# A change to a kernel

A Trainium2 kernel in raw Bass. Each change is traced through the code before it is run; then its result is given, and at the end why.

## The inputs

From the reference program:

~~~python
kernel_name = 'mk_adaln_d2_jaxref_r8_9b3cc8'
~~~

The reference program's inputs, by name, type and shape:

~~~text
L0_attn_x: float32 [4, 1024, 128]
L0_attn_Wq: float32 [128, 128]
L0_attn_Wk: float32 [128, 128]
L0_attn_Wv: float32 [256, 128]
L0_attn_Wg: float32 [256, 128]
L0_attn_Wo: float32 [128, 256]
L0_attn_gnorm_w: float32 [64]
L0_ffn_Wm: float32 [128, 128]
L0_ffn_bm: float32 [128]
L0_ffn_expert_emb: float32 [16, 16]
L0_ffn_W1: float32 [16, 16, 64]
L0_ffn_b1: float32 [16, 64]
L0_ffn_W2: float32 [16, 64, 16]
L0_ffn_b2: float32 [16, 16]
L0_ffn_Wo: float32 [128, 128]
L0_ffn_bo: float32 [128]
L0_c: float32 [4, 128]
L0_wmod: float32 [128, 768]
L1_attn_Q: float32 [64, 128, 16]
L1_attn_K: float32 [64, 128, 16]
L1_attn_V: float32 [64, 128, 16]
L1_attn_W: float32 [128, 64, 16]
L1_ffn_w_gate: float32 [352, 128]
L1_ffn_w_up: float32 [352, 128]
L1_ffn_w_down: float32 [128, 352]
L1_c: float32 [4, 128]
L1_wmod: float32 [128, 768]
~~~

## The kernel

This version passes the check below. Parts that the changes do not touch are left out, as marked.

~~~python
from contextlib import ExitStack
import concourse.bass as bass
from concourse import mybir
F32 = mybir.dt.float32
BF16 = mybir.dt.bfloat16
U32 = mybir.dt.uint32
ALU = mybir.AluOpType
ACT = mybir.ActivationFunctionType
AX_X = mybir.AxisListType.X
ds = bass.ds
B, T, D = 4, 1024, 128
P = 128
TB = T // P
NT = B * TB
GT = 4
GW = GT * P
NG = TB // GT
EPS = 1e-5
RH, RK, RV = 4, 32, 64
RVW = RH * RV
GH, HD, NE, NI = 8, 16, 16, 64
EP = NE // 2
HW = NE * HD // 2
X_PART = (0, 0, 1, 1, 0, 2)
W_PART = (0, 1, 0, 1, 2, 0)
KX = len(X_PART) * HD
KST = KX + 3
AH, AD = 16, 64
AP = AH // 2
FI = 352
FC = (128, 128, 96)
QB = 16
ROUND = 0.5 * 1.5 * 2.0 ** 23
BELOW_HALF = 1.0 - 2.0 ** -23
BIG = 1e30
ONE = 1
def columns(*items):
    at, where = 0, {}
    for name, width in items:
        where[name] = (at, width)
        at += width
    return where, at
CONSTS, CW = columns(("ident", P), ("chunk_decay", 1), ("gnorm", 1), ("causal", P), ("rank", NE), ("pick", 2 * 32),
                     ("b2", 2), ("bm", 1))
R_CONSTS, RCW = columns(("cos", T), ("sin", T), ("decay_mask", RH * P), ("q_decay", P), ("k_decay", P),
                        ("head_block", RVW))
def freed(base, k, ring):
    return base + max(k - ring + 1, 0)
def block_model_kernel(nc, io, out, stop=4):
    ctx = ExitStack()
    with ctx:
        def sem(name):
            return ctx.enter_context(nc.semaphore(name))
        def sems(prefix, names):
            return {n: sem(prefix + n) for n in names.split()}
        def sb(name, shape, dt=F32):
            return ctx.enter_context(nc.sbuf_tensor(name, shape, dt))
        banks = ctx.enter_context(nc.psum_tensor("banks", [P, 8, 512], F32))
# ... lines 59 to 68 left out
        eps = sb("eps", [P, TB])
        eps_sum = sb("eps_sum", [P, RH])
        ARENA = 43500
        arena = sb("arena", [P, ARENA])
        class Carver:
            def __init__(self, at=0):
                self.at = at
            def __call__(self, *dims, dt=F32):
# ... lines 77 to 89 left out
        def cst(name):
            at, width = CONSTS[name]
            return const[:, at:at + width]
        ident = cst("ident")
        ident16 = sb("ident16", [P, P], BF16)
        causal16 = sb("causal16", [P, P], BF16)
        carve = Carver()
        xn = carve(NG, GT, D)
        hT = carve(NG, GW)
        PHASE = carve.at
# ... lines 100 to 104 left out
        OVER = carve.at
# ... lines 106 to 138 left out
        carve3 = Carver(PHASE)
        w_qkv = carve3(3, D)
        w_z = carve3(AP, D)
        q_pair = carve3(T)
        k_pair = carve3(T)
        v_pair = carve3(TB, 2 * AD)
        probs = carve3(4, T)
        probsT = carve3(4, T)
        yT = carve3(AP, T)
        neg_max = carve3(2 * TB)
        denom = carve3(2 * TB)
        inv_den = carve3(2 * TB)
        carve4 = Carver(PHASE)
        FW = GT * FI
# ... lines 153 to 189 left out
        delta = carve(2, D)
        assert carve.at <= W1_AT, carve.at
        def rcst(name):
            at, width = R_CONSTS[name]
            return r_const[:, at:at + width]
        parts_dram = nc.dram_tensor("parts_dram", (2 * B, P, 3, GW), BF16).ap()
        wT_dram = nc.dram_tensor("wT_dram", (2 * B, P, GW), F32).ap()
        delta_g = sb("delta_g", [P, GT, D])
        loaded = sems("loaded_", "const mod x retention experts")
        setup = sems("setup_", "pool tanh twice silu wide mm evac cols abs sign rows wo")
# ... lines 200 to 210 left out
        a = sems("a_", "xn xnT hT w wz q k v q_sb k_sb v_sb s max exp inv norm pT even odd pv y z delta x bn mv")
# ... lines 212 to 217 left out
            def __init__(self, eng, chain_sem):
                self.eng, self.sem, self.base, self.k = eng, chain_sem, 0, 0
            def at(self, base):
                self.base, self.k = base, 0
            def link(self, ins):
                ins.then_inc(self.sem, 1)
                self.k += 1
                self.eng.wait_ge(self.sem, self.base + self.k)
        def bank(n):
            return banks[:, n, :]
        def apart(eng):
            eng.sem_inc(kept_apart, 1)
        def rstd_of_batch(pool, phase, b):
            n = phase * B + b
            cols = ds(b * TB, TB)
            pool.wait_ge(stats_ready, n + 1)
            apart(pool)
            pool.tensor_tensor(rstd[:, cols], meanvar[:, cols, 1], eps[:, :], ALU.add).then_inc(var_ready, 1)
            pool.wait_ge(var_ready, n + 1)
            apart(pool)
            pool.tensor_tensor(rstd[:, cols], rstd[:, cols], minus_half[:, :], ALU.pow).then_inc(rstd_ready, 1)
        def norm_group(dve, phase, sg, b, g):
            if g == 0:
                dve.wait_ge(rstd_ready, phase * B + b + 1)
            dve.wait_ge(sg["xnT"], ONE + freed(NG * b, g, NG))
            for k in range(GT):
                tile = b * TB + g * GT + k
                dve.tensor_scalar(xn[:, g, k, :], x[:, ds(tile, 1), :], meanvar[:, ds(tile, 1), 0],
                                  rstd[:, ds(tile, 1)], ALU.subtract, ALU.mult).then_inc(sg["xn"], 1)
        def transpose_group(pe, sg, b, g, to):
            for k in range(GT):
                pe.wait_ge(sg["xn"], ONE + TB * b + GT * g + k + 1)
                last = pe.transpose(bank(to)[:, k * P:(k + 1) * P], xn[:, g, k, :], ident)
            last.then_inc(sg["xnT"], 1)
        def modulate_group(act, sg, b, g, layer, shift, scale, frm):
            act.wait_ge(sg["xnT"], ONE + NG * b + g + 1)
            apart(act)
            act.activation(hT[:, g, :], bank(frm), ACT.Identity, scale=mod_cols[:, layer, scale, ds(b, 1)],
                           bias=mod_cols[:, layer, shift, ds(b, 1)]).then_inc(sg["hT"], 1)
        def keep_stats(dve, sg, b):
            dve.wait_ge(sg["mv"], ONE + TB * b + TB)
            apart(dve)
            dve.tensor_copy(meanvar[:, ds(TB * b, TB), :], tile_meanvar[:, :, :]).then_inc(stats_ready, 1)
        def update_tile(dve, sg, n, tile, gated, t):
            dve.wait_ge(sg["delta"], ONE + n + 1)
            dve.tensor_tensor(x[:, ds(tile, 1), :], x[:, ds(tile, 1), :], gated, ALU.add).then_inc(sg["x"], 1)
            dve.wait_ge(sg["x"], ONE + n + 1)
            apart(dve)
            dve.bn_stats(tile_stats[:, t, :], x[:, ds(tile, 1), :]).then_inc(sg["bn"], 1)
            dve.wait_ge(sg["bn"], ONE + n + 1)
            apart(dve)
            dve.bn_aggr(tile_meanvar[:, t, :], tile_stats[:, t, :]).then_inc(sg["mv"], 1)
        ROUTE_STEPS = 14
        def split(dve, to, rest, frm, done, base):
            chain = Chain(dve, done)
            chain.at(ONE + base)
            chain.link(dve.tensor_copy(to[:, 0, :], frm))
            chain.link(dve.tensor_tensor(rest, frm, to[:, 0, :], ALU.subtract))
            chain.link(dve.tensor_copy(to[:, 1, :], rest))
            chain.link(dve.tensor_tensor(to[:, 2, :], rest, to[:, 1, :], ALU.subtract))
        def route_group(dve, chain, b, g):
            def by(a):
                return a.rearrange("p (n e) -> p n e", e=NE)
            n = GT * GH
            R = {k: by(v[:, g, :]) for k, v in route.items()}
            m = {k: v[:, g, :] for k, v in small.items()}
            W = {k: v.unsqueeze(2).broadcast_to([P, n, NE]) for k, v in m.items()}
# ... lines 285 to 306 left out
        QUANT_STEPS = 9
        def quantise(dve, chain, to, frm, width):
            def by(v):
                return v.rearrange("p (n q) -> p n q", q=QB)
            def small(v):
                return v[:, 0:width // QB]
            def wide(v):
                return v[:, 0:width // QB].unsqueeze(2).broadcast_to([P, width // QB, QB])
# ... lines 315 to 324 left out
        def update_group(dve, sg, frm, n, b, g, layer, row, last=False):
            group = ds(TB * b + GT * g, GT)
            gates = mod_rows[:, ds(layer * B + b, 1), row, :].broadcast_to([P, GT, D])
            dve.tensor_tensor(delta_g[:, :, :], frm.rearrange("p (k d) -> p k d", k=GT), gates, ALU.mult).then_inc(sg["delta"], 1)
            dve.wait_ge(sg["delta"], ONE + n + 1)
            dve.tensor_tensor(x[:, group, :], x[:, group, :], delta_g[:, :, :], ALU.add).then_inc(sg["x"], 1)
            dve.wait_ge(sg["x"], ONE + n + 1)
            apart(dve)
            if last:
                return
            for k in range(GT):
                dve.bn_stats(tile_stats[:, GT * g + k, :], x[:, ds(TB * b + GT * g + k, 1), :]).then_inc(sg["bn"], 1)
            dve.wait_ge(sg["bn"], ONE + GT * n + GT)
            apart(dve)
            for k in range(GT):
                dve.bn_aggr(tile_meanvar[:, GT * g + k, :], tile_stats[:, GT * g + k, :]).then_inc(sg["mv"], 1)
            if g == NG - 1:
                keep_stats(dve, sg, b)
        PIECES_BEFORE = [sum(2 * (1 + k // GT) for k in range(i)) for i in range(TB + 1)]
        PIECES = PIECES_BEFORE[TB]
        def take_turned(eng, n, i, hh):
            done = a[("even", "odd")[hh]]
            for half in range(1 + i // GT):
                w = min(GW, (i + 1) * P - half * GW)
                eng.wait_ge(a["pT"], ONE + PIECES * n + PIECES_BEFORE[i] + 2 * half + hh + 1)
                if half == 0:
                    eng.wait_ge(a["pv"], ONE + freed(TB * n, i, 2))
                to = probsT[:, 2 * (i % 2) + hh, half * GW:half * GW + w]
                if hh == 0:
                    eng.tensor_copy(to, bank(4)[:, 0:w]).then_inc(done, 1)
                else:
                    eng.activation(to, bank(5)[:, 0:w], ACT.Copy).then_inc(done, 1)
        @block.sync
        def _(sp):
            sp.dma_start(const[:, :], io["const"]).then_inc(loaded["const"], 16)
            sp.dma_start(r_const, io["r_const"]).then_inc(loaded["const"], 16)
            sp.dma_start(cT, io["cT"]).then_inc(loaded["mod"], 16)
            sp.dma_start(wmod[:, 0, :], io["wmod0"]).then_inc(loaded["mod"], 16)
            sp.dma_start(wmod[:, 1, :], io["wmod1"]).then_inc(loaded["mod"], 16)
            for b in range(B):
                sp.dma_start(x[:, b * TB:(b + 1) * TB, :],
# ... lines 366 to 395 left out
                def widen(c2, c):
                    by_expert = wT_dram[ds(c, 1)].rearrange("o (n e) t -> e (o n) t", e=NE // 2)
                    for x8 in range(NE // 2):
                        sp.dma_start(w_wide[x8 * HD:(x8 + 1) * HD, c2, :, :],
                                     by_expert[x8:x8 + 1].broadcast_to([HD, 2 * GH, GW])).then_inc(e[f"wide{c2}"], 16)
# ... lines 401 to 409 left out
            if stop >= 3:
                sp.wait_ge(e["x"], ONE + NG * B)
                sp.dma_start(w_z, io["wz"]).then_inc(a["wz"], 16)
                with sp.Fori(0, B) as b:
                    with sp.Fori(0, AP) as p:
                        sp.wait_ge(a["v"], ONE + AP * b + p)
                        sp.dma_start(w_qkv, io["qkv"][ds(p, 1)].rearrange("o c n d -> (o c) n d")).then_inc(a["w"], 16)
            if stop >= 4:
                sp.wait_ge(f["zero"], ONE + 1)
                for n, name in enumerate(("w_gate", "w_up")):
                    full = 2 * P
                    sp.dma_start(w_raw[:, 3 * P * n:3 * P * n + full].rearrange("p (c k) -> p c k", c=2),
                                 io[name][0:full, :].rearrange("(c p) k -> p c k", p=P)).then_inc(f["w"], 16)
                    sp.dma_start(w_raw[0:FI - full, 3 * P * n + full:3 * P * (n + 1)], io[name][full:FI, :]).then_inc(f["w"], 16)
                sp.dma_start(w_raw[:, 6 * P:6 * P + FI], io["w_down"]).then_inc(f["w"], 16)
# ... lines 425 to 442 left out
        def _(pool):
# ... lines 444 to 446 left out
            pool.memset(eps[:, :], EPS).then_inc(setup["pool"], 1)
            pool.memset(eps_sum[:, :], EPS * RV).then_inc(setup["pool"], 1)
            pool.wait_ge(setup["pool"], 3)
# ... lines 450 to 488 left out
            if stop >= 3:
                with pool.Fori(0, B) as b:
                    rstd_of_batch(pool, 2, b)
                    with pool.Fori(0, AP) as p:
                        for i in range(TB):
                            for hh in range(2):
                                u = 2 * i + hh
                                n = (i + 1) * P
                                pool.wait_ge(a["inv"], ONE + 2 * TB * (AP * b + p) + u + 1)
                                row = probs[:, 2 * (i % 2) + hh, 0:n]
                                pool.tensor_tensor(row, row, inv_den[:, u:u + 1].broadcast_to([P, n]), ALU.mult).then_inc(a["norm"], 1)
            if stop >= 4:
                pool.wait_ge(a["x"], ONE + NG * B)
                pool.memset(w_raw, 0.0).then_inc(f["zero"], 1)
# ... lines 503 to 505 left out
        def _(act):
# ... lines 507 to 551 left out
            if stop >= 2:
# ... lines 553 to 569 left out
                with act.Fori(0, NG * B) as c:
# ... lines 571 to 577 left out
                    act.wait_ge(e["out"], ONE + c)
                    act.activation(combT, bank(6), ACT.Copy).then_inc(e["combT"], 1)
            if stop >= 3:
                with act.Fori(0, B) as b:
                    for g in range(NG):
                        modulate_group(act, a, b, g, 1, 0, 1, g)
                    with act.Fori(0, AP) as p:
                        n = AP * b + p
                        act.wait_ge(a["q"], ONE + n + 1)
                        act.activation(q_pair, banks[:, 0:2, :].rearrange("p n t -> p (n t)"), ACT.Copy, scale=1.0 / (2 * AD)).then_inc(a["q_sb"], 1)
                        act.wait_ge(a["v"], ONE + n + 1)
                        act.activation(v_pair.rearrange("p t v -> p (t v)"), banks[:, 4:6, :].rearrange("p n t -> p (n t)"), ACT.Copy).then_inc(a["v_sb"], 1)
                        for step in range(TB + 2):
                            if step < TB:
                                for hh in range(2):
                                    u = 2 * step + hh
                                    slot = 2 * (step % 2) + hh
                                    w = (step + 1) * P
                                    act.wait_ge(a["max"], ONE + 2 * TB * n + u + 1)
                                    act.wait_ge(a["pT"], ONE + PIECES * n + PIECES_BEFORE[max(step - 1, 0)])
                                    act.activation(probs[:, slot, 0:w], banks[:, 2 * hh:2 * hh + 2, :].rearrange("p n t -> p (n t)")[:, 0:w],
                                                   ACT.Exp, bias=neg_max[:, u:u + 1], accum_out=denom[:, u:u + 1]).then_inc(a["exp"], 1)
                            if 1 <= step <= TB:
                                take_turned(act, n, step - 1, 1)
                            if step in (GT + 1, TB + 1):
                                half = step // TB
                                act.wait_ge(a["pv"], ONE + TB * n + GT * half + GT)
                                if half == 0:
                                    act.wait_ge(a["z"], ONE + 2 * b)
                                apart(act)
                                act.activation(yT[:, ds(p, 1), half * GW:(half + 1) * GW].rearrange("p o t -> p (o t)"), bank(6 + half), ACT.Copy).then_inc(a["y"], 1)
            if stop >= 4:
                for n, (to, width) in enumerate(((gateT, 3 * P), (upT, 3 * P))):
                    act.wait_ge(f["wT"], ONE + n + 1)
                    act.activation(to, bank(n)[:, 0:width], ACT.Copy).then_inc(f["wT_sb"], 1)
                act.wait_ge(f["wT"], ONE + 3)
                act.activation(downT[:, 0:2, :], bank(2)[:, 0:2 * P].rearrange("p (c n) -> p c n", c=2), ACT.Copy).then_inc(f["wT_sb"], 1)
# ... lines 615 to 633 left out
        def _(pe):
# ... lines 635 to 743 left out
                def hidden_unit(cj, u):
                    pe.wait_ge(e["gelu"], ONE + 4 * cj + u + 1)
                    for n in range(2):
                        pair = 2 * u + n
                        last = pe.matmul(bank(2 * (u % 2) + n), w1_stack[0:KST, pair * P:(pair + 1) * P],
                                         stack_flat[0:KST, ds(cj, 1), :].rearrange("k o t -> k (o t)"), start=True, stop=True)
                    last.then_inc(e["hid"], 1)
                def outputs(cj, half):
                    pe.wait_ge(e["gelu"], ONE + 2 + 4 * cj + 2 * half + 2)
                    pe.wait_ge(e["z"], ONE + 2 * cj + half + 1)
                    for n in range(4):
                        last = pe.matmul(bank(4 + half)[32 * n:32 * n + 32, :], w2_pairs[:, 4 * half + n, :],
                                         hidden[:, 2 * half + n // 2, n % 2 * GW:(n % 2 + 1) * GW], start=True, stop=True)
                    last.then_inc(e["mm2"], 1)
                def head_group(cj, last=False):
                    for half in range(2):
                        if not (last and half):
                            for u in range(2):
                                hidden_unit(cj + half, (2 * (1 - half)) + u)
                        outputs(cj, half)
# ... lines 764 to 783 left out
                def chunk(c, c2, last=False):
                    with pe.Fori(0, GH - last) as j:
                        head_group(GH * c + j)
                    if last:
                        head_group(GH * c + GH - 1, last=True)
                    combine(c, c2)
# ... lines 790 to 794 left out
            if stop >= 3:
                pe.wait_ge(e["delta"], ONE + NG * B)
                pe.wait_ge(mask16, 2)
                with pe.Fori(0, B) as b:
                    for g in range(NG):
                        pe.wait_ge(a["delta"], ONE + NG * b)
                        transpose_group(pe, a, b, g, g)
                    with pe.Fori(0, AP) as p:
                        n = AP * b + p
                        pe.wait_ge(a["hT"], ONE + NG * b + NG)
                        pe.wait_ge(a["w"], ONE + 16 * n + 16)
                        pe.wait_ge(a["exp"], ONE + 2 * TB * n)
                        for m, done in enumerate(("q", "k")):
                            for g in range(NG):
                                last = pe.matmul(bank(2 * m + g), w_qkv[:, m, :], hT[:, g, :], start=True, stop=True)
                            last.then_inc(a[done], 1)
                        pe.wait_ge(a["even"], ONE + PIECES // 2 * n)
                        pe.wait_ge(a["odd"], ONE + PIECES // 2 * n)
                        for t in range(TB):
                            last = pe.matmul(bank(4 + t // GT)[:, t % GT * P:(t % GT + 1) * P], hT[:, t // GT, t % GT * P:(t % GT + 1) * P],
                                             w_qkv[:, 2, :], start=True, stop=True)
                        last.then_inc(a["v"], 1)
                        pe.wait_ge(a["q_sb"], ONE + n + 1)
                        pe.wait_ge(a["k_sb"], ONE + n + 1)
                        for step in range(TB + 2):
                            if step < TB:
                                i = step
                                for hh in range(2):
                                    head = slice(hh * AD, (hh + 1) * AD)
                                    if i:
                                        pe.wait_ge(a["exp"], ONE + 2 * TB * n + 2 * (i - 1) + hh + 1)
                                    for at in range(0, (i + 1) * P, GW):
                                        w = min(GW, (i + 1) * P - at)
                                        pe.matmul(bank(2 * hh + at // GW)[:, 0:w], q_pair[head, i * P:(i + 1) * P], k_pair[head, at:at + w],
                                                  start=True, stop=False, skip_group_check=True)
                                    diag = i * P % GW
                                    pe.matmul(bank(2 * hh + i // GT)[:, diag:diag + P], ident16[:, :], causal16[:, :], start=False, stop=True,
                                              skip_group_check=True).then_inc(a["s"], 1)
                            if 2 <= step:
                                i = step - 2
                                if i == 0:
                                    pe.wait_ge(a["v_sb"], ONE + n + 1)
                                if i % GT == 0:
                                    pe.wait_ge(a["y"], ONE + 2 * n)
                                pe.wait_ge(a["even"], ONE + PIECES // 2 * n + PIECES_BEFORE[i + 1] // 2)
                                pe.wait_ge(a["odd"], ONE + PIECES // 2 * n + PIECES_BEFORE[i + 1] // 2)
                                for kk in range(i + 1):
                                    for hh in range(2):
                                        last = pe.matmul(bank(6 + i // GT)[hh * AD:(hh + 1) * AD, i % GT * P:(i % GT + 1) * P],
                                                         v_pair[:, kk, hh * AD:(hh + 1) * AD], probsT[:, 2 * (i % 2) + hh, kk * P:(kk + 1) * P],
                                                         start=(kk == 0), stop=(kk == i), skip_group_check=True)
                                last.then_inc(a["pv"], 1)
                            if 1 <= step <= TB:
                                i = step - 1
                                for half in range(1 + i // GT):
                                    for hh in range(2):
                                        if half == 0:
                                            pe.wait_ge(a["norm"], ONE + 2 * TB * n + 2 * i + hh + 1)
                                        pe.wait_ge(a[("even", "odd")[hh]], ONE + PIECES // 2 * n + PIECES_BEFORE[i] // 2 + half)
                                        if i == 0:
                                            pe.wait_ge(a["v_sb"], ONE + n + 1)
                                        for kk in range(GT * half, min(GT * half + GT, i + 1)):
                                            last = pe.transpose(bank(4 + hh)[:, kk % GT * P:(kk % GT + 1) * P],
                                                                probs[:, 2 * (i % 2) + hh, kk * P:(kk + 1) * P], ident)
                                        last.then_inc(a["pT"], 1)
                    pe.wait_ge(a["wz"], ONE + 16)
                    pe.wait_ge(a["y"], ONE + 2 * AP * b + 2 * AP)
                    pe.wait_ge(a["exp"], ONE + 2 * TB * AP * b + 2 * TB * AP)
                    for t in range(TB):
                        for p in range(AP):
# ... lines 865 to 912 left out
        def _(dve):
# ... lines 914 to 1000 left out
                        dve.tensor_tensor(delta[:, t % 2, :], bank(0)[:, 0:D], mod_rows[:, ds(b, 1), 0, :].rearrange("p o d -> p (o d)"), ALU.mult).then_inc(r["delta"], 1)
# ... lines 1002 to 1031 left out
            if stop >= 3:
                dve.tensor_copy(ident16[:, :], ident).then_inc(mask16, 1)
                dve.tensor_copy(causal16[:, :], cst("causal")).then_inc(mask16, 1)
                with dve.Fori(0, B) as b:
                    for g in range(NG):
                        norm_group(dve, 2, a, b, g)
                    with dve.Fori(0, AP) as p:
                        n = AP * b + p
                        dve.wait_ge(a["k"], ONE + n + 1)
                        dve.tensor_copy(k_pair, banks[:, 2:4, :].rearrange("p n t -> p (n t)")).then_inc(a["k_sb"], 1)
                        for step in range(TB + 1):
                            if step < TB:
                                for hh in range(2):
                                    u = 2 * step + hh
                                    dve.wait_ge(a["s"], ONE + 2 * TB * n + u + 1)
                                    dve.wait_ge(a["exp"], ONE + 2 * TB * n)
                                    dve.tensor_reduce(neg_max[:, u:u + 1], banks[:, 2 * hh:2 * hh + 2, :].rearrange("p n t -> p (n t)")[:, 0:(step + 1) * P],
                                                      AX_X, ALU.max, negate=True).then_inc(a["max"], 1)
                            if step >= 1:
                                take_turned(dve, n, step - 1, 0)
                            if step < TB:
                                for hh in range(2):
                                    u = 2 * step + hh
                                    dve.wait_ge(a["exp"], ONE + 2 * TB * n + u + 1)
                                    dve.wait_ge(a["norm"], ONE + 2 * TB * n)
                                    dve.reciprocal(inv_den[:, u:u + 1], denom[:, u:u + 1]).then_inc(a["inv"], 1)
# ... lines 1058 to 1073 left out
                                              rstd[:, ds(tile, 1)], ALU.subtract, ALU.mult).then_inc(f["xn"], 1)
# ... lines 1075 to 1097 left out
def kernel(**inputs):
# ... lines 1099 to 1101 left out
    def f(name):
        return np.asarray(inputs[name])
    const, r_const = np.zeros((P, CW), np.float32), np.zeros((P, RCW), np.float32)
    def put(name, a):
        to, (at, width) = (const, CONSTS[name]) if name in CONSTS else (r_const, R_CONSTS[name])
        to[:a.shape[0], at:at + width] = a
    inv = (np.float32(1.0) / np.float32(10000.0) ** (np.arange(0, RK, 2, dtype=np.float32) / np.float32(RK))).astype(np.float32)
# ... lines 1109 to 1111 left out
    put("cos", np.tile(cos, (2 * RH, 1)))
    put("sin", np.tile(np.concatenate([-sin, sin]), (RH, 1)))
# ... lines 1114 to 1124 left out
    put("rank", np.tile(NE - np.arange(NE), (P, 1)))
# ... lines 1126 to 1131 left out
    def swapped(w):
        return w.reshape(RH, 2, RK // 2, D)[:, ::-1].reshape(RH * RK, D)
# ... lines 1134 to 1166 left out
    io = {}
    for name in arrays:
        a = np.ascontiguousarray(arrays[name])
        arrays[name] = a
        io[name] = nc.dram_tensor(f"in_{name}", a.shape, mybir.dt.from_np(a.dtype), kind="ExternalInput").ap()
    out = nc.dram_tensor("out_0", (B, T, D), F32, kind="ExternalOutput").ap()
# ... lines 1173 to 1176 left out
~~~

## The check

Each version is built for the chip and then run in the instruction-level simulator with its race detector on. The run must end, and the outputs must be finite and agree with the reference within bounds. A version can fail by a data race, a semaphore race, a deadlock, NaN or inf, wrong values, a read of memory that it has not written, or a refusal by the build. The simulator fills memory that was never written with NaN and refuses most reads of bytes that still belong to an earlier tile. The race detector takes semaphore waits and drains, with what follows from them, as order. Queue order serves between TensorE's matmuls and transposes, except in the row-tile case below; on another engine it does not order a compute instruction's write after an earlier compute instruction's read, whatever the distance. It also counts as data races, when nothing orders them, two engines on one PSUM bank and 32-partition quadrant, reads included; two matmuls from different row tiles of one tiling mode into one bank and quadrant; and two Pool instructions in which different Q7 cores both read or both write the same 16 partitions, the cores being counted from each operand's start partition. A wait on an engine's compute instruction covers its earlier compute instructions. Most reads of SBUF or PSUM bytes last written under another tensor's name are refused, padding included.

## Change 1, to the kernel above

~~~diff
--- before.py
+++ after.py
@@ -137,17 +137,16 @@
         g_abs = carve(2 * B, D)
         g_sign = carve(2 * B, D)
         carve3 = Carver(PHASE)
-        w_qkv = carve3(3, D)
+        w_qkv = carve3(2, 3, D)
         w_z = carve3(AP, D)
-        q_pair = carve3(T)
-        k_pair = carve3(T)
-        v_pair = carve3(TB, 2 * AD)
+        q_pair = carve3(2, T)
+        k_pair = carve3(2, T)
+        v_pair = carve3(2, TB, 2 * AD)
         probs = carve3(4, T)
         probsT = carve3(4, T)
         yT = carve3(AP, T)
         neg_max = carve3(2 * TB)
         denom = carve3(2 * TB)
-        inv_den = carve3(2 * TB)
         carve4 = Carver(PHASE)
         FW = GT * FI
         w_raw = carve4(6 * P + FI)
@@ -208,7 +207,7 @@
         e = sems("e_", "xn xnT hT wm t logits l0 exp parts parts_out0 parts_out1 wT_out0 wT_out1 spread w wT wT_sbuf step ones "
                        "hid gelu mm2 z comb combT out delta x bn mv w1_parts w1_rows wide0 wide1")
         e_route = sem("e_route")
-        a = sems("a_", "xn xnT hT w wz q k v q_sb k_sb v_sb s max exp inv norm pT even odd pv y z delta x bn mv")
+        a = sems("a_", "xn xnT hT w0 w1 wz proj q_sb k_sb v_sb s max exp norm pT even odd pv y z delta x bn mv")
         f = sems("f_", "zero w xn rows rows_q rows_qT wq wT wT_sb x_sb up tanh gated hidden hidden_q hT h_sb out delta x")
         mask16 = sem("mask16")
         f_step = sem("f_step")
@@ -342,18 +341,35 @@
                 keep_stats(dve, sg, b)
         PIECES_BEFORE = [sum(2 * (1 + k // GT) for k in range(i)) for i in range(TB + 1)]
         PIECES = PIECES_BEFORE[TB]
-        def take_turned(eng, n, i, hh):
+        def take_turned(eng, n, i, hh, prev):
             done = a[("even", "odd")[hh]]
             for half in range(1 + i // GT):
                 w = min(GW, (i + 1) * P - half * GW)
                 eng.wait_ge(a["pT"], ONE + PIECES * n + PIECES_BEFORE[i] + 2 * half + hh + 1)
                 if half == 0:
-                    eng.wait_ge(a["pv"], ONE + freed(TB * n, i, 2))
+                    eng.wait_ge(a["pv"], ONE + TB * n + i - 1 + (i == 0 and not prev))
                 to = probsT[:, 2 * (i % 2) + hh, half * GW:half * GW + w]
                 if hh == 0:
                     eng.tensor_copy(to, bank(4)[:, 0:w]).then_inc(done, 1)
                 else:
                     eng.activation(to, bank(5)[:, 0:w], ACT.Copy).then_inc(done, 1)
+        PROJECTIONS = (("q", 0), ("k", 0), ("q", 1), ("k", 1), ("v", 0), ("v", 1))
+        TAKEN_BY_SCALAR = (0, 2, 4)
+        def take_projection(eng, n, parity, m, frm):
+            name, g = PROJECTIONS[m]
+            eng.wait_ge(a["proj"], ONE + len(PROJECTIONS) * n + m + 1)
+            to = {"q": q_pair[:, parity, g * GW:(g + 1) * GW], "k": k_pair[:, parity, g * GW:(g + 1) * GW],
+                  "v": v_pair[:, parity, g * GT:(g + 1) * GT, :].rearrange("p t v -> p (t v)")}[name]
+            if m in TAKEN_BY_SCALAR:
+                eng.activation(to, bank(frm), ACT.Copy, scale=1.0 / (2 * AD) if name == "q" else 1.0).then_inc(a[name + "_sb"], 1)
+            else:
+                eng.tensor_copy(to, bank(frm)).then_inc(a[name + "_sb"], 1)
+        def pairs_of_batch(eng, b, pair):
+            pair(AP * b, 0, 0, False, 0)
+            with eng.Fori(0, AP // 2 - 1) as i:
+                pair(AP * b + 2 * i + 1, 2 * i + 1, 1, True, i + 1)
+                pair(AP * b + 2 * i + 2, 2 * i + 2, 0, True, i + 1)
+            pair(AP * b + AP - 1, AP - 1, 1, True, None)
         @block.sync
         def _(sp):
             sp.dma_start(const[:, :], io["const"]).then_inc(loaded["const"], 16)
@@ -410,10 +426,20 @@
             if stop >= 3:
                 sp.wait_ge(e["x"], ONE + NG * B)
                 sp.dma_start(w_z, io["wz"]).then_inc(a["wz"], 16)
+                def load_pair(p, parity):
+                    sp.dma_start(w_qkv[:, parity, :, :], io["qkv"][ds(p, 1)].rearrange("o c n d -> (o c) n d")).then_inc(a[f"w{parity}"], 16)
+                for parity in range(2):
+                    load_pair(parity, parity)
                 with sp.Fori(0, B) as b:
-                    with sp.Fori(0, AP) as p:
-                        sp.wait_ge(a["v"], ONE + AP * b + p)
-                        sp.dma_start(w_qkv, io["qkv"][ds(p, 1)].rearrange("o c n d -> (o c) n d")).then_inc(a["w"], 16)
+                    with sp.Fori(0, AP // 2 - 1) as i:
+                        for parity in range(2):
+                            sp.wait_ge(a["proj"], ONE + len(PROJECTIONS) * (AP * b + 2 * i + parity + 1))
+                            load_pair(2 * i + parity + 2, parity)
+                    for parity in range(2):
+                        sp.wait_ge(a["proj"], ONE + len(PROJECTIONS) * (AP * b + AP - 2 + parity + 1))
+                        load_pair(parity, parity)
+                for parity in range(2):
+                    sp.wait_ge(a[f"w{parity}"], ONE + 16 * (AP // 2 * B + 1))
             if stop >= 4:
                 sp.wait_ge(f["zero"], ONE + 1)
                 for n, name in enumerate(("w_gate", "w_up")):
@@ -494,9 +520,9 @@
                             for hh in range(2):
                                 u = 2 * i + hh
                                 n = (i + 1) * P
-                                pool.wait_ge(a["inv"], ONE + 2 * TB * (AP * b + p) + u + 1)
+                                pool.wait_ge(a["exp"], ONE + 2 * TB * (AP * b + p) + u + 1)
                                 row = probs[:, 2 * (i % 2) + hh, 0:n]
-                                pool.tensor_tensor(row, row, inv_den[:, u:u + 1].broadcast_to([P, n]), ALU.mult).then_inc(a["norm"], 1)
+                                pool.tensor_tensor(row, row, denom[:, u:u + 1].broadcast_to([P, n]), ALU.divide).then_inc(a["norm"], 1)
             if stop >= 4:
                 pool.wait_ge(a["x"], ONE + NG * B)
                 pool.memset(w_raw, 0.0).then_inc(f["zero"], 1)
@@ -581,31 +607,40 @@
                 with act.Fori(0, B) as b:
                     for g in range(NG):
                         modulate_group(act, a, b, g, 1, 0, 1, g)
-                    with act.Fori(0, AP) as p:
-                        n = AP * b + p
-                        act.wait_ge(a["q"], ONE + n + 1)
-                        act.activation(q_pair, banks[:, 0:2, :].rearrange("p n t -> p (n t)"), ACT.Copy, scale=1.0 / (2 * AD)).then_inc(a["q_sb"], 1)
-                        act.wait_ge(a["v"], ONE + n + 1)
-                        act.activation(v_pair.rearrange("p t v -> p (t v)"), banks[:, 4:6, :].rearrange("p n t -> p (n t)"), ACT.Copy).then_inc(a["v_sb"], 1)
-                        for step in range(TB + 2):
-                            if step < TB:
-                                for hh in range(2):
-                                    u = 2 * step + hh
-                                    slot = 2 * (step % 2) + hh
-                                    w = (step + 1) * P
-                                    act.wait_ge(a["max"], ONE + 2 * TB * n + u + 1)
-                                    act.wait_ge(a["pT"], ONE + PIECES * n + PIECES_BEFORE[max(step - 1, 0)])
-                                    act.activation(probs[:, slot, 0:w], banks[:, 2 * hh:2 * hh + 2, :].rearrange("p n t -> p (n t)")[:, 0:w],
-                                                   ACT.Exp, bias=neg_max[:, u:u + 1], accum_out=denom[:, u:u + 1]).then_inc(a["exp"], 1)
-                            if 1 <= step <= TB:
-                                take_turned(act, n, step - 1, 1)
-                            if step in (GT + 1, TB + 1):
-                                half = step // TB
-                                act.wait_ge(a["pv"], ONE + TB * n + GT * half + GT)
-                                if half == 0:
-                                    act.wait_ge(a["z"], ONE + 2 * b)
-                                apart(act)
-                                act.activation(yT[:, ds(p, 1), half * GW:(half + 1) * GW].rearrange("p o t -> p (o t)"), bank(6 + half), ACT.Copy).then_inc(a["y"], 1)
+                    def take_y(n, p, half):
+                        act.wait_ge(a["pv"], ONE + TB * n + GT * half + GT)
+                        apart(act)
+                        act.activation(yT[:, ds(p, 1), half * GW:(half + 1) * GW].rearrange("p o t -> p (o t)"), bank(6 + half),
+                                       ACT.Copy).then_inc(a["y"], 1)
+                    def pair(n, p, parity, prev, next_turn):
+                        for step in range(TB):
+                            for hh in range(2):
+                                u = 2 * step + hh
+                                w = (step + 1) * P
+                                act.wait_ge(a["max"], ONE + 2 * TB * n + u + 1)
+                                turned = PIECES_BEFORE[step - 1] if step else (PIECES_BEFORE[TB - 1] - PIECES if prev else 0)
+                                act.wait_ge(a["pT"], ONE + PIECES * n + turned)
+                                act.activation(probs[:, 2 * (step % 2) + hh, 0:w], banks[:, 2 * hh:2 * hh + 2, :].rearrange("p n t -> p (n t)")[:, 0:w],
+                                               ACT.Exp, bias=neg_max[:, u:u + 1], accum_out=denom[:, u:u + 1]).then_inc(a["exp"], 1)
+                            if next_turn is not None and step == TB - 2:
+                                take_projection(act, n + 1, 1 - parity, 0, 6)
+                            if step:
+                                take_turned(act, n, step - 1, 1, prev)
+                            elif prev:
+                                take_turned(act, n - 1, TB - 1, 1, True)
+                            if prev and step == 1:
+                                take_y(n - 1, p - 1, 1)
+                            if step == GT + 1:
+                                take_y(n, p, 0)
+                            if next_turn is not None and step >= TB - 2:
+                                take_projection(act, n + 1, 1 - parity, 2 * (step - TB + 3), 6)
+                        if next_turn is None:
+                            take_turned(act, n, TB - 1, 1, True)
+                            take_y(n, p, 1)
+                    act.wait_ge(a["z"], ONE + 2 * b)
+                    for m in TAKEN_BY_SCALAR:
+                        take_projection(act, AP * b, 0, m, 2 + m)
+                    pairs_of_batch(act, b, pair)
             if stop >= 4:
                 for n, (to, width) in enumerate(((gateT, 3 * P), (upT, 3 * P))):
                     act.wait_ge(f["wT"], ONE + n + 1)
@@ -799,64 +834,92 @@
                     for g in range(NG):
                         pe.wait_ge(a["delta"], ONE + NG * b)
                         transpose_group(pe, a, b, g, g)
-                    with pe.Fori(0, AP) as p:
-                        n = AP * b + p
-                        pe.wait_ge(a["hT"], ONE + NG * b + NG)
-                        pe.wait_ge(a["w"], ONE + 16 * n + 16)
-                        pe.wait_ge(a["exp"], ONE + 2 * TB * n)
-                        for m, done in enumerate(("q", "k")):
-                            for g in range(NG):
-                                last = pe.matmul(bank(2 * m + g), w_qkv[:, m, :], hT[:, g, :], start=True, stop=True)
-                            last.then_inc(a[done], 1)
-                        pe.wait_ge(a["even"], ONE + PIECES // 2 * n)
-                        pe.wait_ge(a["odd"], ONE + PIECES // 2 * n)
-                        for t in range(TB):
-                            last = pe.matmul(bank(4 + t // GT)[:, t % GT * P:(t % GT + 1) * P], hT[:, t // GT, t % GT * P:(t % GT + 1) * P],
-                                             w_qkv[:, 2, :], start=True, stop=True)
-                        last.then_inc(a["v"], 1)
-                        pe.wait_ge(a["q_sb"], ONE + n + 1)
-                        pe.wait_ge(a["k_sb"], ONE + n + 1)
-                        for step in range(TB + 2):
-                            if step < TB:
-                                i = step
-                                for hh in range(2):
-                                    head = slice(hh * AD, (hh + 1) * AD)
-                                    if i:
-                                        pe.wait_ge(a["exp"], ONE + 2 * TB * n + 2 * (i - 1) + hh + 1)
-                                    for at in range(0, (i + 1) * P, GW):
-                                        w = min(GW, (i + 1) * P - at)
-                                        pe.matmul(bank(2 * hh + at // GW)[:, 0:w], q_pair[head, i * P:(i + 1) * P], k_pair[head, at:at + w],
-                                                  start=True, stop=False, skip_group_check=True)
-                                    diag = i * P % GW
-                                    pe.matmul(bank(2 * hh + i // GT)[:, diag:diag + P], ident16[:, :], causal16[:, :], start=False, stop=True,
-                                              skip_group_check=True).then_inc(a["s"], 1)
-                            if 2 <= step:
-                                i = step - 2
-                                if i == 0:
-                                    pe.wait_ge(a["v_sb"], ONE + n + 1)
-                                if i % GT == 0:
-                                    pe.wait_ge(a["y"], ONE + 2 * n)
-                                pe.wait_ge(a["even"], ONE + PIECES // 2 * n + PIECES_BEFORE[i + 1] // 2)
-                                pe.wait_ge(a["odd"], ONE + PIECES // 2 * n + PIECES_BEFORE[i + 1] // 2)
-                                for kk in range(i + 1):
-                                    for hh in range(2):
-                                        last = pe.matmul(bank(6 + i // GT)[hh * AD:(hh + 1) * AD, i % GT * P:(i % GT + 1) * P],
-                                                         v_pair[:, kk, hh * AD:(hh + 1) * AD], probsT[:, 2 * (i % 2) + hh, kk * P:(kk + 1) * P],
-                                                         start=(kk == 0), stop=(kk == i), skip_group_check=True)
-                                last.then_inc(a["pv"], 1)
-                            if 1 <= step <= TB:
-                                i = step - 1
-                                for half in range(1 + i // GT):
-                                    for hh in range(2):
-                                        if half == 0:
-                                            pe.wait_ge(a["norm"], ONE + 2 * TB * n + 2 * i + hh + 1)
-                                        pe.wait_ge(a[("even", "odd")[hh]], ONE + PIECES // 2 * n + PIECES_BEFORE[i] // 2 + half)
-                                        if i == 0:
-                                            pe.wait_ge(a["v_sb"], ONE + n + 1)
-                                        for kk in range(GT * half, min(GT * half + GT, i + 1)):
-                                            last = pe.transpose(bank(4 + hh)[:, kk % GT * P:(kk % GT + 1) * P],
-                                                                probs[:, 2 * (i % 2) + hh, kk * P:(kk + 1) * P], ident)
-                                        last.then_inc(a["pT"], 1)
+                    def project(n, turn, parity, m, to):
+                        name, g = PROJECTIONS[m]
+                        if m == 0:
+                            pe.wait_ge(a[f"w{parity}"], ONE + 16 * turn + 16)
+                        which = "qkv".index(name)
+                        if name != "v":
+                            last = pe.matmul(bank(to), w_qkv[:, parity, which, :], hT[:, g, :], start=True, stop=True)
+                        else:
+                            for k in range(GT):
+                                last = pe.matmul(bank(to)[:, k * P:(k + 1) * P], hT[:, g, k * P:(k + 1) * P], w_qkv[:, parity, which, :],
+                                                 start=True, stop=True)
+                        last.then_inc(a["proj"], 1)
+                    def project_next(n, turn, parity, m):
+                        if m == 0:
+                            pe.wait_ge(a["y"], ONE + 2 * (n - 1) + 1)
+                        else:
+                            name, g = PROJECTIONS[m - 1]
+                            pe.wait_ge(a[name + "_sb"], ONE + 2 * n + g + 1)
+                        project(n, turn, parity, m, 6)
+                    def scores_of(n, parity, i, prev):
+                        if i % GT == 0:
+                            pe.wait_ge(a["q_sb"], ONE + 2 * n + i // GT + 1)
+                            pe.wait_ge(a["k_sb"], ONE + 2 * n + i // GT + 1)
+                        for hh in range(2):
+                            head = slice(hh * AD, (hh + 1) * AD)
+                            if i or prev:
+                                pe.wait_ge(a["exp"], ONE + 2 * TB * n + 2 * (i - 1) + hh + 1)
+                            for at in range(0, (i + 1) * P, GW):
+                                w = min(GW, (i + 1) * P - at)
+                                pe.matmul(bank(2 * hh + at // GW)[:, 0:w], q_pair[head, parity, i * P:(i + 1) * P], k_pair[head, parity, at:at + w],
+                                          start=True, stop=False, skip_group_check=True)
+                            diag = i * P % GW
+                            pe.matmul(bank(2 * hh + i // GT)[:, diag:diag + P], ident16[:, :], causal16[:, :], start=False, stop=True,
+                                      skip_group_check=True).then_inc(a["s"], 1)
+                    def values_of(n, parity, i):
+                        if i == 0:
+                            pe.wait_ge(a["v_sb"], ONE + 2 * n + 2)
+                        if i == GT:
+                            pe.wait_ge(a["y"], ONE + 2 * n)
+                        pe.wait_ge(a["even"], ONE + PIECES // 2 * n + PIECES_BEFORE[i + 1] // 2)
+                        pe.wait_ge(a["odd"], ONE + PIECES // 2 * n + PIECES_BEFORE[i + 1] // 2)
+                        for kk in range(i + 1):
+                            for hh in range(2):
+                                last = pe.matmul(bank(6 + i // GT)[hh * AD:(hh + 1) * AD, i % GT * P:(i % GT + 1) * P],
+                                                 v_pair[:, parity, kk, hh * AD:(hh + 1) * AD], probsT[:, 2 * (i % 2) + hh, kk * P:(kk + 1) * P],
+                                                 start=(kk == 0), stop=(kk == i), skip_group_check=True)
+                        last.then_inc(a["pv"], 1)
+                    def turn_probs(n, i):
+                        for half in range(1 + i // GT):
+                            for hh in range(2):
+                                if half == 0:
+                                    pe.wait_ge(a["norm"], ONE + 2 * TB * n + 2 * i + hh + 1)
+                                pe.wait_ge(a[("even", "odd")[hh]], ONE + PIECES // 2 * n + PIECES_BEFORE[i] // 2 + half)
+                                for kk in range(GT * half, min(GT * half + GT, i + 1)):
+                                    last = pe.transpose(bank(4 + hh)[:, kk % GT * P:(kk % GT + 1) * P],
+                                                        probs[:, 2 * (i % 2) + hh, kk * P:(kk + 1) * P], ident)
+                                last.then_inc(a["pT"], 1)
+                    def pair(n, p, parity, prev, next_turn):
+                        turn = AP // 2 * b + next_turn
+                        for step in range(TB):
+                            def next_piece(slot):
+                                if next_turn is not None and step >= TB - 2:
+                                    project_next(n + 1, turn, 1 - parity, 3 * (step - TB + 2) + slot)
+                            scores_of(n, parity, step, prev)
+                            next_piece(0)
+                            if step >= 2:
+                                values_of(n, parity, step - 2)
+                            elif prev:
+                                values_of(n - 1, 1 - parity, TB - 2 + step)
+                            next_piece(1)
+                            if step >= 1:
+                                if step == 1 and not prev:
+                                    pe.wait_ge(a["q_sb"], ONE + 2 * n + 2)
+                                    pe.wait_ge(a["k_sb"], ONE + 2 * n + 2)
+                                turn_probs(n, step - 1)
+                            elif prev:
+                                turn_probs(n - 1, TB - 1)
+                            next_piece(2)
+                        if next_turn is None:
+                            values_of(n, parity, TB - 2)
+                            turn_probs(n, TB - 1)
+                            values_of(n, parity, TB - 1)
+                    pe.wait_ge(a["hT"], ONE + NG * b + NG)
+                    for m in range(len(PROJECTIONS)):
+                        project(AP * b, AP // 2 * b, 0, m, 2 + m)
+                    pairs_of_batch(pe, b, pair)
                     pe.wait_ge(a["wz"], ONE + 16)
                     pe.wait_ge(a["y"], ONE + 2 * AP * b + 2 * AP)
                     pe.wait_ge(a["exp"], ONE + 2 * TB * AP * b + 2 * TB * AP)
@@ -1035,26 +1098,27 @@
                 with dve.Fori(0, B) as b:
                     for g in range(NG):
                         norm_group(dve, 2, a, b, g)
-                    with dve.Fori(0, AP) as p:
-                        n = AP * b + p
-                        dve.wait_ge(a["k"], ONE + n + 1)
-                        dve.tensor_copy(k_pair, banks[:, 2:4, :].rearrange("p n t -> p (n t)")).then_inc(a["k_sb"], 1)
-                        for step in range(TB + 1):
-                            if step < TB:
-                                for hh in range(2):
-                                    u = 2 * step + hh
-                                    dve.wait_ge(a["s"], ONE + 2 * TB * n + u + 1)
-                                    dve.wait_ge(a["exp"], ONE + 2 * TB * n)
-                                    dve.tensor_reduce(neg_max[:, u:u + 1], banks[:, 2 * hh:2 * hh + 2, :].rearrange("p n t -> p (n t)")[:, 0:(step + 1) * P],
-                                                      AX_X, ALU.max, negate=True).then_inc(a["max"], 1)
-                            if step >= 1:
-                                take_turned(dve, n, step - 1, 0)
-                            if step < TB:
-                                for hh in range(2):
-                                    u = 2 * step + hh
-                                    dve.wait_ge(a["exp"], ONE + 2 * TB * n + u + 1)
-                                    dve.wait_ge(a["norm"], ONE + 2 * TB * n)
-                                    dve.reciprocal(inv_den[:, u:u + 1], denom[:, u:u + 1]).then_inc(a["inv"], 1)
+                    def pair(n, p, parity, prev, next_turn):
+                        for step in range(TB):
+                            for hh in range(2):
+                                u = 2 * step + hh
+                                dve.wait_ge(a["s"], ONE + 2 * TB * n + u + 1)
+                                dve.tensor_reduce(neg_max[:, u:u + 1], banks[:, 2 * hh:2 * hh + 2, :].rearrange("p n t -> p (n t)")[:, 0:(step + 1) * P],
+                                                  AX_X, ALU.max, negate=True).then_inc(a["max"], 1)
+                            if next_turn is not None and step >= TB - 2:
+                                take_projection(dve, n + 1, 1 - parity, 2 * (step - TB + 2) + 1, 6)
+                            if step:
+                                take_turned(dve, n, step - 1, 0, prev)
+                            elif prev:
+                                take_turned(dve, n - 1, TB - 1, 0, True)
+                        if next_turn is not None:
+                            take_projection(dve, n + 1, 1 - parity, 5, 6)
+                        else:
+                            take_turned(dve, n, TB - 1, 0, True)
+                    for m in range(len(PROJECTIONS)):
+                        if m not in TAKEN_BY_SCALAR:
+                            take_projection(dve, AP * b, 0, m, 2 + m)
+                    pairs_of_batch(dve, b, pair)
                     for g in range(NG):
                         dve.wait_ge(a["z"], ONE + NG * b + g + 1)
                         update_group(dve, a, bank(g), NG * b + g, b, g, 1, 0)
~~~

### Trace

1. The diff, in order.
- Arena: `w_qkv`, `q_pair`, `k_pair` and `v_pair` get two parities; `inv_den` goes.
- Semaphores: `w`, `q`, `k`, `v`, `inv` go; `w0`, `w1`, `proj` come.
- `take_turned` gets `prev` and a new `pv` count. `take_projection` and `pairs_of_batch` are new.
- SP: weights are prefetched by parity, with a final wait on `w0`/`w1`.
- Pool: divides by `denom` after `exp`.
- Act: `pair`, with the next pair's projections in bank 6 and `take_y` moved.
- PE: first projections in banks 2 to 7, later ones in bank 6, with scores, values and turns staggered across pairs.
- DVE: the same staggering, with the reciprocal removed.

2. Space. carve3 holds 768+1024+2048*3+4096*2+8192+32 = 24352 words, which with PHASE near 2048 is far below 43500. The larger extent is first written behind `sp.wait_ge(e["x"], ONE + NG * B)` and the projections that depend on those loads.

3. Is `w_qkv` overwritten while PE reads it? The reload of parity 0 at i=0, b=0 waits for `proj` 1+6, so all six projections of pair 0 are done. In the last trip, b=3, parity 1 waits for 1+6*32. The matching PE waits are `16*turn+16`, with turn 0 to 15. Each reload is issued only after PE has met the previous wait, so no increments of two loads mix in one wait.

4. Scores and probabilities. For pair n, step 0, hh=0, PE waits for `exp` ONE+16n-1, which is pair n-1's u=14, the last user of banks 0 and 1. hh=1 waits for u=15, which covers banks 2 and 3. Exp at step 0 waits for `pT` through turn 6 of pair n-1, so slots 0 and 1 are free. That turn itself waited for Pool's `norm`, so overwriting `denom[:,0]` also follows Pool's read. At step 7 the wait covers turn 5, which shared its slots. `neg_max` is rewritten only after `s`, and PE reached that after the older exps.

5. `probsT`. For i=0 with prev, the copy waits for `pv` 1+8n-1, so values 6 of pair n-1 have finished with slots 0 and 1. For i=1 it waits for 1+8n, so values 7 are done. For i=2 it waits for 1+8n+1, so values 0 are done. Without prev, i=0 waits for 1+8n, which is already reached. Every count agrees with slot reuse.

6. Bank 6 in steps 6 and 7. The m=0 projection waits for `y` ONE+2n+1, so Act has taken the first half of pair n. Each later m waits for its predecessor's `_sb`. PE values 4 and 5 use bank 7. The next pair's values 0 wait for `v_sb` 2(n+1)+2, covering the last DVE read of bank 6. Bank 7 is reused at i=4 after `y` ONE+2n, which Act gives at step 1. At a batch start, banks 2 and 3 are guarded by the first `q_sb`/`k_sb`, banks 4 and 5 by the second pair of waits before turn 0, and banks 6 and 7 by `v_sb` 2n+2. `v_sb` has two incrementing engines, but at a batch start only the sum 2 is waited for, and later m=5 is issued after m=4 was counted.

7. Can the engines lock? At step 6 PE does scores, m=0, values 4, m=1, turn 5, m=2. Act does exp, takes m=0, odd copy 5, m=2. DVE does maxima, m=1, even copy 5. PE's m=1 needs Act's m=0, which follows only exp 6. At step 7 m=3 needs q_sb of m=2, m=4 needs DVE's m=3, and m=5 needs Act's m=4, which follows odd copy 6 after turn 6. At the next step 0, values 6 need copies 6 and turn 7 needs norm 7, all already issuable. No cycle appears. Act's `yT` writes follow the `z` wait at the batch start.

8. The parity buffers for the next pair: q and k of pair n-1 were last read long before `proj` of pair n+1, and PE's increment covers earlier matmuls. `v_pair` of the other parity is last read by values 7 of pair n-1 at step 1, before its overwrite at step 7.

9. The last loads. Per parity there is one initial load, then in each batch 3 from `sp.Fori(0, AP // 2 - 1)` and one from the tail: 1+4*4 = 17. PE consumes turns 0 to 15, which is 16 loads. The 17th of each parity, issued in b=3, has no consumer. Who waits for it? Only `sp.wait_ge(a[f"w{parity}"], ONE + 16 * (AP // 2 * B + 1))`, that is 1+16*17 = 273, on SP.

10. Who touches those bytes next? `carve4 = Carver(PHASE)` makes `w_raw` its first carve, 6*128+352 = 1120 words, while `w_qkv` is the first 768 words at the same PHASE. Pool executes `pool.wait_ge(a["x"], ONE + NG * B)` and then `pool.memset(w_raw, 0.0)`. `a["x"]` comes from DVE after `z`, and PE's waits on `w0`/`w1` stop at 1+16*16 = 257. SP's wait at 273 is followed by `sp.wait_ge(f["zero"], ONE + 1)`; SP waits for Pool, and Pool never waits for SP there. In the old code the last `w` load was consumed by PE before `z`, which did order this memset. That chain is lost for the extra load.

11. Does elapsed time help? The DMA page of the Trainium skill says the completion semaphore is the ordering for landed data. The two DMA writes and the Pool memset write the same bytes with no path between them, and being far apart in time is not a wait.

12. Building: PE's `turn = AP // 2 * b + next_turn` is evaluated also for the last pair, where `next_turn` is None. The value is then unused. Whether the loop expression rejects None at once is builder behaviour that the code does not show; if it does, the build stops. Pool's `ALU.divide` has no PSUM operand, and the Trainium skill does not say whether the operation is refused.

13. Weighing: the pipeline's own counts close. The unconsumed 17th loads against Pool's `w_raw` memset form an unordered pair of writes on every schedule, so a data race is the forecast. A build stop at the None addition is the main alternative.

Verdict before the run: it fails with a data race (chance of passing: 4 in 100).

### Result

The version was refused by the build.

~~~text
AssertionError: tensor_tensor on nc.gpsimd: divide with in0 dt.float32, in1 dt.float32 and out dt.float32 has no Pool-engine datapath: with a floating-point out the Pool engine runs only pow, or add, subtract and mult on floating-point inputs (neuron-cc: NCC_IBIR766 "the Pool engine only supports pow/add/subtract/mult for float TensorTensor", or NCC_IXCG966 / NCC_IXCG083 when in0 is a 32- or 64-bit integer); use nc.vector.tensor_tensor
  line 1237, in kernel: block_model_kernel(nc, io, out)
  line 468, in block_model_kernel: @block.gpsimd
  line 525, in _: pool.tensor_tensor(row, row, denom[:, u:u + 1].broadcast_to([P, n]), ALU.divide).then_inc(a["norm"], 1)
~~~

## Trying a fix

The message refuses line 525, Pool's `tensor_tensor` with `ALU.divide`: with a floating-point output, Pool runs only pow, add, subtract and mult. Change 1 put the divide there when it removed `inv_den`, `inv` and the DVE reciprocal. Step 12 only raised the possibility. A repair must give Pool a reciprocal to multiply by, ordered after `exp`. DVE can invert `denom` in place, so `inv_den` need not return; `inv` orders Pool behind it. Two separate faults stood behind the refusal and are mended too. Steps 9 and 10 name the unconsumed seventeenth loads, which race with `pool.memset(w_raw, 0.0)`; Pool must wait for 273 on `w0` and `w1`. Step 12 names `AP // 2 * b + next_turn`, likely to fail on None.

~~~diff
--- before.py
+++ after.py
@@ -208,5 +208,5 @@
                        "hid gelu mm2 z comb combT out delta x bn mv w1_parts w1_rows wide0 wide1")
         e_route = sem("e_route")
-        a = sems("a_", "xn xnT hT w0 w1 wz proj q_sb k_sb v_sb s max exp norm pT even odd pv y z delta x bn mv")
+        a = sems("a_", "xn xnT hT w0 w1 wz proj q_sb k_sb v_sb s max exp inv norm pT even odd pv y z delta x bn mv")
         f = sems("f_", "zero w xn rows rows_q rows_qT wq wT wT_sb x_sb up tanh gated hidden hidden_q hT h_sb out delta x")
         mask16 = sem("mask16")
@@ -521,9 +521,11 @@
                                 u = 2 * i + hh
                                 n = (i + 1) * P
-                                pool.wait_ge(a["exp"], ONE + 2 * TB * (AP * b + p) + u + 1)
+                                pool.wait_ge(a["inv"], ONE + 2 * TB * (AP * b + p) + u + 1)
                                 row = probs[:, 2 * (i % 2) + hh, 0:n]
-                                pool.tensor_tensor(row, row, denom[:, u:u + 1].broadcast_to([P, n]), ALU.divide).then_inc(a["norm"], 1)
+                                pool.tensor_tensor(row, row, denom[:, u:u + 1].broadcast_to([P, n]), ALU.mult).then_inc(a["norm"], 1)
             if stop >= 4:
                 pool.wait_ge(a["x"], ONE + NG * B)
+                for parity in range(2):
+                    pool.wait_ge(a[f"w{parity}"], ONE + 16 * (AP // 2 * B + 1))
                 pool.memset(w_raw, 0.0).then_inc(f["zero"], 1)
                 with pool.Fori(0, B) as b:
@@ -893,5 +895,5 @@
                                 last.then_inc(a["pT"], 1)
                     def pair(n, p, parity, prev, next_turn):
-                        turn = AP // 2 * b + next_turn
+                        turn = None if next_turn is None else AP // 2 * b + next_turn
                         for step in range(TB):
                             def next_piece(slot):
@@ -1112,4 +1114,8 @@
                             elif prev:
                                 take_turned(dve, n - 1, TB - 1, 0, True)
+                            for hh in range(2):
+                                u = 2 * step + hh
+                                dve.wait_ge(a["exp"], ONE + 2 * TB * n + u + 1)
+                                dve.reciprocal(denom[:, u:u + 1], denom[:, u:u + 1]).then_inc(a["inv"], 1)
                         if next_turn is not None:
                             take_projection(dve, n + 1, 1 - parity, 5, 6)
~~~

Pool now multiplies, as it did before the change. `exp`, `inv`, `norm` and `pT` order each use of `denom` before Act overwrites it for the next pair. DVE's new waits need only exps whose maxima it has already issued, so no cycle appears. Pool's waits close the memset race, and the last pair no longer adds None. The main risk is another fault in the staggered pairs or in left-out lines that the early refusal hid. Chance of passing: 77 in 100.

The patched version passed the check.

The pass confirms that replacing the divide clears the refusal; the patched version was not run on a chip. The patch cures the fault for the check. It gives up one part of the change: DVE again computes a reciprocal. "A repair must give Pool a reciprocal to multiply by" is too strong: the multiply by a reciprocal could likely also move to DVE. Pool's own `ALU.pow`, used in `rstd_of_batch`, might also give the reciprocal on Pool. "Two separate faults stood behind the refusal" is unproven: no run tested the `w0`/`w1` waits or the None guard alone.

## Why change 1 failed

The deciding rule comes from the message: it depends on operation and dtype, and a float32 divide is outside Pool's list wherever the operands lie. The builder asserts while it traces the Pool block, so nothing is simulated. Before the change `dve.reciprocal` did the inversion, and the printed Pool arithmetic kept to `ALU.mult`, `ALU.add` and `ALU.pow`.

On a chip. The build refuses this version, so no program exists and nothing reaches a chip.

The trace in hindsight. Step 12 went wrong. It named `ALU.divide` and then checked only that no operand lies in PSUM, which left the operation itself unchecked, and step 13 dropped it from the ranking and forecast a data race. An ALU operation that no printed Pool line uses deserved a place there as a possible build refusal.

Steps 9 and 10 count correctly: 17 loads per parity, the last unconsumed, with 273 awaited on SP alone. That race was not run; in the patched version Pool waits for 273 on both semaphores before the memset. The None addition of step 12 would likely have been a second build stop in the later PE block. It was not run either, and the patched version guards it.

To carry over. When a change gives a Pool `tensor_tensor` a new ALU operation with a floating-point output, check it against pow, and against add, subtract and mult on floating-point inputs, before tracing any ordering, since a build refusal comes before every race.
